# A change to a kernel

A Trainium2 kernel in raw Bass. Each change is traced through the code before it is run; then its result is given, and at the end why.

## The inputs

The reference program's inputs, by name, type and shape:

~~~text
x: float32 [16, 256, 256]
ctx_1024: float32 [16, 120, 256]
g_xattn: float32 [1]
g_ffn: float32 [1]
L0_xattn_pe: float32 [512, 64]
L0_xattn_W_in: float32 [256, 256]
L0_xattn_b_in: float32 [256]
L0_xattn_g_ln: float32 [256]
L0_xattn_beta_ln: float32 [256]
L0_xattn_Wp1: float32 [64, 320]
L0_xattn_bp1: float32 [320]
L0_xattn_Wp2: float32 [320, 256]
L0_xattn_bp2: float32 [256]
L0_xattn_a: float32 [1]
L0_xattn_g1: float32 [256]
L0_xattn_be1: float32 [256]
L0_xattn_W1a: float32 [256, 512]
L0_xattn_b1a: float32 [512]
L0_xattn_W1b: float32 [512, 256]
L0_xattn_b1b: float32 [256]
L0_xattn_g2: float32 [256]
L0_xattn_be2: float32 [256]
L0_xattn_W2a: float32 [256, 512]
L0_xattn_b2a: float32 [512]
L0_xattn_W2b: float32 [512, 256]
L0_xattn_b2b: float32 [256]
L0_ffn_Wm: float32 [256, 256]
L0_ffn_bm: float32 [256]
L0_ffn_expert_emb: float32 [32, 16]
L0_ffn_W1: float32 [16, 32, 128]
L0_ffn_b1: float32 [16, 128]
L0_ffn_W2: float32 [16, 128, 32]
L0_ffn_b2: float32 [16, 32]
L0_ffn_Wo: float32 [256, 256]
L0_ffn_bo: float32 [256]
~~~

## The kernel

This version passes the check below. Parts that the changes do not touch are left out, as marked.

~~~python
import itertools
from contextlib import ExitStack
import numpy as np
import concourse.bass as bass
from concourse import mybir
ALU = mybir.AluOpType
ACT = mybir.ActivationFunctionType
AX = mybir.AxisListType
F32 = mybir.dt.float32
F16 = mybir.dt.float16
NB = 8
NC = 32
CH = 8
L = 316
K2 = 60
SL = CH * 256
TR = 5
SC = 64.0
EPS = 1e-5
BIG = -1e30
NH = 3
N = 256
C_G1, C_BE1, C_B1A, C_G2, C_BE2, C_B2A, C_BM = 0, 2, 4, 8, 10, 12, 16
C_BP1, C_BP2, C_A, C_GX, C_GF, C_B2 = 18, 21, 23, 24, 25, 26
C_N = 42
R_BIN, R_GLN, R_BLN, R_B1B, R_B2B, R_BO = range(6)
THREE = ("hh", "hl", "lh")
UPTO = {1: 3, 2: 7, 3: 11, 4: 15, 5: 19, 6: 23, 7: 27, 8: 32}
ROUTE = (1, 2, 3, 5, 6, 8, 9, 11, 12, 14, 15, 17, 18, 19)
WT_AT = {32 * b - 11: b for b in range(1, NB)}
LG_AT, EXP_AT = 26, 28
def turn2(b):
    return 8 if b == 0 else 7 + 2 * b
def turn3(b):
    return 10 + 2 * b if b < 7 else 23
def chunks(s):
    return range(UPTO.get(s - 1, 0), UPTO.get(s, 0))
def transposer_uses():
    out = [("conv", NC - 1, 0), ("flip", NC - 1, 0)]
    for s in range(NB):
        out += [("turn", turn2(s), k) for k in range(2)]
        if s >= 2:
            out += [("head", s - 2, g) for g in range(2)]
        if s >= 1:
            out += [("turn", turn3(s - 1), k) for k in range(2)]
    out += [("wt", 0, 0), ("head", 6, 0), ("head", 6, 1), ("turn", 23, 0), ("turn", 23, 1), ("head", 7, 0), ("head", 7, 1)]
    return out
def output_uses():
    out = []
    for n in range(N + 1):
        if n in WT_AT:
            out.append(("wt", WT_AT[n]))
        if n == LG_AT:
            out.append(("lg", 7))
        if n >= 1:
            out.append(("down", n - 1))
        if n >= 32 and n % 32 in (4, 7, 10, 13):
            out.append(("fin", 4 * (n // 32 - 1) + (n % 32 - 4) // 3))
    return out + [("fin", 28 + t) for t in range(4)]
def flamingo_kernel(nc, xd, ctxT, peT, wp1, wp2, win, w1a, w1b, w2a, w2b, wm, wo,
                    ew1, ew2, eb, cols, rows, ident, ramp, tvec, ones, out):
    with ExitStack() as ctx:
        def sb(name, cols_, dt=F32):
            return ctx.enter_context(nc.sbuf_tensor(name, [128, cols_], dt))
        def sem(name):
            return ctx.enter_context(nc.semaphore(name))
        XR = sb("XR", 8192)
        DC = sb("DC", 8192)
        RA = sb("RA", 16384)
        WK = sb("WK", 11264)
        W1 = {h: sb("W1" + h, 2048, F16) for h in "hl"}
        W2 = {h: sb("W2" + h, 2048, F16) for h in "hl"}
        WM = {h: sb("WM" + h, 512, F16) for h in "hl"}
        WO = {h: sb("WO" + h, 512, F16) for h in "hl"}
        EB = {h: sb("EB" + h, 64, F16) for h in "hl"}
        EW1 = sb("EW1", 2048, F16)
        EW2 = sb("EW2", 512)
        CV = sb("CV", C_N)
        BR = sb("BR", 512, F16)
        RB = sb("RB", 256)
        ON = sb("ON", 128, F16)
        ID = sb("ID", 128)
        RMP = sb("RMP", 512)
        SM = sb("SM", 512)
        PT = ctx.enter_context(nc.psum_tensor("PT", [128, 1024], F32))
        PA = ctx.enter_context(nc.psum_tensor("PA", [128, 2048], F32))
        PB = ctx.enter_context(nc.psum_tensor("PB", [128, 1024], F32))
        wpd = nc.dram_tensor("wpd", [2, 2, 256 * L], F16, kind="Internal")
        wtd = nc.dram_tensor("wtd", [NB, 128, 512], F32, kind="Internal")
        RZ = W2["l"][:, 0:1536].bitcast(F32)
        RVS = WK[0:33, 10240:10752]
        GX, GF, GXS, GFS = SM[:, 2:3], SM[:, 3:4], SM[:, 4:5], SM[:, 5:6]
        XS = [WK[:, 1024 * i:1024 * i + 1024] for i in range(2)]
        hid = RA[:, 2112:3648]
        wnd = RA[:, 3648:4160]
        whf = RA[:, 4160:6688].rearrange("p (k a n) -> p k a n", k=2, a=2)[:, :, :, 0:L]
        whs = {h: RA[:, 6688 + 632 * i:6688 + 632 * (i + 1)].bitcast(F16).rearrange("p (k a n) -> p k a n", k=2, a=2)
               for i, h in enumerate("hl")}
        ZH = RA[:, 10240:12288].bitcast(F16).rearrange("p (b d) -> p b d", b=16)
        ZL = RA[:, 12288:14336].bitcast(F16).rearrange("p (b d) -> p b d", b=16)
# ... lines 101 to 105 left out
        XN = WK[:, 2048:3072]
        XT = [{h: WK[:, 3072 + 1024 * i + 512 * j:3072 + 1024 * i + 512 * j + 512].bitcast(F16)
               for j, h in enumerate("hl")} for i in range(2)]
        XF = [WK[:, 5120 + 512 * k:5632 + 512 * k] for k in range(2)]
        S = {h: WK[:, 6144 + 1024 * j:6144 + 1024 * j + 1024].bitcast(F16) for j, h in enumerate("hl")}
        SF = [WK[:, 8192 + 512 * i:8192 + 512 * i + 512] for i in range(4)]
        SMX = WK[:, 10240:11264]
        CO = [RMP, EW2]
        WSP = DC
        DC4 = DC[:, :].rearrange("p (b h d) -> p h d b", b=16, h=2)
        CS, CF = PT[:, 0:512], PT[:, 512:1024]
        TS = RA[:, :].bitcast(F16).rearrange("p (h n) -> p h n", h=8)
        SXB = W1["l"][:, :].bitcast(F32)
        RQ, RF, WH = SXB[:, 0:512], SXB[:, 512:1024], SMX[:, 512:1024]
        rm, rs_, rm2, rr, rm0 = (SM[:, 320 + 32 * i:352 + 32 * i] for i in range(5))
        HB = [WK[:, 2048 * i:2048 * i + 2048] for i in range(NH)]
        WB = [W1["h"][:, :].bitcast(F32), DC[:, 0:1024], W2["h"][:, :].bitcast(F32), W2["l"][:, :].bitcast(F32)]
        PR = [WK[:, 7168:7680], WK[:, 7680:8192], SMX[:, 0:512]]
        AC = [WK[:, 8192 + 512 * i:8192 + 512 * i + 512] for i in range(2)]
        CM = {h: WK[:, 9216 + 512 * j:9216 + 512 * j + 512].bitcast(F16) for j, h in enumerate("hl")}
        OB = [WK[:, 6144 + 512 * i:6144 + 512 * i + 512] for i in range(2)]
        PRE = [PA[:, 0:1024], PA[:, 1024:2048], PT[:, :]]
        pt_list = transposer_uses()
        pt_at = {u: i for i, u in enumerate(pt_list)}
        po_list = output_uses()
        po_at = {u: i for i, u in enumerate(po_list)}
        def pt(kind, i, k):
            if kind == "turn" and i < NB:
                return PA[:, 512 * k:512 * k + 512]
            i = pt_at[kind, i, k] % 2
            return PT[:, 512 * i:512 * i + 512]
        def po(*use):
            i = po_at[use] % 2
            return PB[:, 512 * i:512 * i + 512]
        def row(i):
            return RZ[:, 256 * i:256 * i + 256]
        def col(i):
            return CV[:, i:i + 1]
        def slot(c):
            return RA[:, (c % TR) * SL:(c % TR + 1) * SL].bitcast(F16)
        def heads_of(b):
            return {h: WSP[:, 1024 * b + 512 * j:1024 * b + 512 * j + 512].bitcast(F16) for j, h in enumerate("hl")}
        def ranked(b):
            return WSP[:, 1024 * b + 512:1024 * b + 1024]
        def weighed(b):
            return WSP[:, 1024 * b:1024 * b + 512]
        def iteration(n):
            return n // 32, n // 16 % 2, n % 16
        l_x = [[sem(f"l_x{k}{i}") for i in range(2)] for k in range(2)]
        l_h, l_cv, l_w1a, l_h2, l_id, l_z = (sem("l_" + n) for n in ("h", "cv", "w1a", "h2", "id", "z"))
        l_rv, l_w1, l_w2, l_w3, l_one, l_bo = (sem("l_" + n) for n in ("rv", "w1", "w2", "w3", "one", "bo"))
        s_wp = sem("s_wp")
        l_T = [sem(f"l_T{i}") for i in range(TR)]
        s_ts = [sem(f"s_ts{b}") for b in range(NB)]
        s_out = [sem(f"s_out{u}") for u in range(2)]
        s_wt = [sem(f"s_wt{b}") for b in range(NB)]
        l_wb = [sem(f"l_wb{i}") for i in range(4)]
        p_hid, p_tap, p_ctx, p_turn, p_l1, p_l2 = (sem("p_" + n) for n in ("hid", "tap", "ctx", "turn", "l1", "l2"))
        p_conv, p_flip, p_head, p_lg, p_wt = (sem("p_" + n) for n in ("conv", "flip", "head", "lg", "wt"))
        p_up, p_down, p_fin = (sem("p_" + n) for n in ("up", "down", "fin"))
        a_tanh, a_w1h, a_hid, a_ea, a_wnd, a_br = (sem("a_" + n) for n in ("tanh", "w1h", "hid", "ea", "wnd", "br"))
        a_zn, a_zh, a_w2h, a_wm, a_wo, a_eb, a_ew = (sem("a_" + n) for n in ("zn", "zh", "w2h", "wm", "wo", "eb", "ew"))
        a_hi, a_turn, a_silu, a_co, a_hh, a_head = (sem("a_" + n) for n in ("hi", "turn", "silu", "co", "hh", "head"))
        a_exp, a_wt, a_gelu = (sem("a_" + n) for n in ("exp", "wt", "gelu"))
        v_gs, v_w1l, v_ea, v_tap, v_whs, v_ctx = (sem("v_" + n) for n in ("gs", "w1l", "ea", "tap", "whs", "ctx"))
        v_zst, v_zag, v_zep, v_znm, v_zn, v_zgb = (sem("v_" + n) for n in ("zst", "zag", "zep", "znm", "zn", "zgb"))
        v_zl, v_dc, v_x0, v_cs = (sem("v_" + n) for n in ("zl", "dc", "x0", "cs"))
        v_rv, v_br, v_w2l, v_wm, v_wo, v_eb, v_ew = (sem("v_" + n) for n in ("rv", "br", "w2l", "wm", "wo", "eb", "ew"))
        v_st, v_ag, v_ep, v_nm = (sem("v_" + n) for n in ("st", "ag", "ep", "nm"))
        v_out, v_gate, v_sum, v_max, v_rd, v_rt = (sem("v_" + n) for n in ("out", "gate", "sum", "max", "rd", "rt"))
        v_mul, v_cm, v_fin, v_wt = (sem("v_" + n) for n in ("mul", "cm", "fin", "wt"))
        g_half, g_zero, g_one, g_zpow, g_pow = (sem("g_" + n) for n in ("half", "zero", "one", "zpow", "pow"))
        g_lo, g_slo, g_gate, g_hlo = (sem("g_" + n) for n in ("lo", "slo", "gate", "hlo"))
        g_bo, g_xo, g_ac, g_cm = (sem("g_" + n) for n in ("bo", "xo", "ac", "cm"))
        def pt_freed(kind, i, k):
            return {"turn": (a_turn, 2 * i + k + 1), "conv": (a_co, i + 1), "flip": (v_dc, i + 1),
                    "head": (a_head, 2 * i + k + 1), "wt": (a_wt, 1)}[kind]
        def po_freed(kind, i):
            return {"down": (v_mul, i + 1), "fin": (v_fin, i + 1), "wt": (v_wt, i), "lg": (v_rd, i + 1)}[kind]
        def xt_freed(t):
            if t < 8:
                return p_l1, 4 * t + 4
            for b in range(NB):
                if t == turn2(b):
                    return p_l1, 4 * (8 + b) + 4
                if t == turn3(b):
                    return p_head, 2 * b + 2
        def gated(b):
            return (v_gate, b + 1) if b < 2 else (g_gate, b - 1)
        def summed(n):
            b, g, e = iteration(n)
            return (g_ac, 15 * (n // 16) + e) if e else (v_mul, n + 1)
        def ew_mixed():
            return v_ew, 2
        def sync_program(sp):
            def load_x(key, b):
                sp.dma_start(XS[b % 2].rearrange("p (t n) -> p t n", t=4),
                             xd[512 * b:512 * b + 512, :].rearrange("(t p) n -> p t n", p=128)).then_inc(l_x[key][b % 2], 16)
            def load_T(c):
                if c < TR:
                    sp.wait_ge(s_wp, 64)
                else:
                    sp.wait_ge(p_conv, c - TR + 1)
                for a in range(2):
                    for i in range(2):
                        src = bass.AP(tensor=wpd, offset=(2 * a + i) * 256 * L + c * CH * L, ap=[[1, K2], [L, CH], [1, 256]])
                        sp.dma_start(slot(c)[a * K2:(a + 1) * K2, i * SL:(i + 1) * SL].rearrange("p (d n) -> p d n", n=256),
                                     src).then_inc(l_T[c % TR], 16)
            def by_part(w):
                return w.rearrange("(k p) n -> p k n", p=128)
# ... lines 216 to 229 left out
            sp.dma_start(XR[:, 1024:2048], by_part(w1b)).then_inc(l_w1, 16)
            for i, h in enumerate("hl"):
                sp.wait_ge(v_whs, i + 1)
                for a in range(2):
# ... lines 234 to 261 left out
            sp.dma_start(EW2[:, :], ew2).then_inc(l_w3, 16)
            sp.dma_start(RMP[:, :], ramp).then_inc(l_w3, 16)
            def spread_heads(b):
                ht = heads_of(b)
                sp.wait_ge(a_hh, 2 * b + 2)
                sp.wait_ge(g_hlo, 2 * b + 2)
                for q in range(4):
                    for r in range(3):
                        sp.dma_start(TS[32 * r:32 * r + 32, q:8:4, 512 * b:512 * b + 512],
                                     ht["hhl"[r]][32 * q:32 * q + 32, :].rearrange("p (g n) -> p g n", g=2)).then_inc(s_ts[b], 16)
            for s in range(NB):
                if s >= 1 and s + 1 < NB:
                    sp.wait_ge(v_out, 8 + s)
                    load_x(1, s + 1)
                if s >= 2:
                    spread_heads(s - 2)
            spread_heads(6)
            def keep_weights(b):
                sp.wait_ge(*((v_wt, b) if b else (a_wt, 1)))
                sp.dma_start(wtd.ap()[b, :, :], weighed(b)).then_inc(s_wt[b], 16)
            def spread_weights(m):
                b, g, e = iteration(2 * m)
                if m >= 4:
                    sp.wait_ge(v_mul, 2 * m - 6)
                if e == 0 and g == 0:
                    sp.wait_ge(s_wt[b], 16)
                for q in range(4):
                    src = bass.AP(tensor=wtd, offset=(128 * b + 32 * q + 16 * g + e) * 512, ap=[[0, 32], [512, 2], [1, 512]])
                    sp.dma_start(WB[m % 4][32 * q:32 * q + 32, :].rearrange("p (e n) -> p e n", e=2), src).then_inc(l_wb[m % 4], 16)
            def store(b, u):
                sp.wait_ge(v_fin, 4 * b + 2 * u + 2)
                r0 = 512 * b + 256 * u
                sp.dma_start(out[r0:r0 + 256, :].rearrange("(t p) n -> p t n", p=128),
                             OB[u].rearrange("p (t n) -> p t n", t=2)).then_inc(s_out[u], 16)
            keep_weights(0)
            for m in range(4):
                spread_weights(m)
            spread_heads(7)
            for n in range(0, N, 2):
                if n // 2 + 4 < N // 2:
                    spread_weights(n // 2 + 4)
                if n % 32 == 22 and n // 32 + 1 < NB:
                    keep_weights(n // 32 + 1)
                if n >= 32 and n % 32 in (8, 14):
                    store(n // 32 - 1, n % 32 // 14)
            for u in range(2):
                store(NB - 1, u)
            for u in range(2):
                sp.wait_ge(s_out[u], 16 * NB)
        def tensor_program(pe):
            def take_pt(*use):
                i = pt_at[use]
                if i >= 2:
                    pe.wait_ge(*pt_freed(*pt_list[i - 2]))
                return pt(*use)
            def take_po(*use):
                i = po_at[use]
                if i >= 2:
                    pe.wait_ge(*po_freed(*po_list[i - 2]))
                return po(*use)
            def taps_hidden():
                pe.wait_ge(l_h, 32)
                for n in range(3):
                    m = 128 if n < 2 else 64
                    pe.matmul(PA[0:m, 512 * n:512 * n + 512], RA[0:64, 512 + 128 * n:512 + 128 * n + m], RA[0:64, 0:512],
                              start=True, stop=True).then_inc(p_hid, 1)
            def taps(d):
                pe.wait_ge(a_hid, 3)
                pe.wait_ge(l_h2, 48)
                for k in range(3):
                    m = 128 if k < 2 else 64
                    a = pe.matmul(PB[:, 512 * d:512 * d + 512], RA[0:m, 832 + 256 * k + 128 * d:832 + 256 * k + 128 * d + 128],
                                  hid[0:m, 512 * k:512 * k + 512], start=(k == 0), stop=(k == 2))
                a.then_inc(p_tap, 1)
            def context(p):
                q0 = 2 * (p % 2)
                pe.wait_ge(l_z, 48)
                if p < 2:
                    pe.wait_ge(a_hid, 3)
                else:
                    pe.wait_ge(v_ctx, p - 1)
                for b in range(4):
                    bb = 4 * p + b
                    for k in range(2):
                        a = pe.matmul(PA[0:120, 512 * q0 + 256 * b:512 * q0 + 256 * b + 256],
                                      DC[:, 1920 * k + 120 * bb:1920 * k + 120 * bb + 120],
                                      XR[:, 7168 + 256 * k:7168 + 256 * k + 256], start=(k == 0), stop=(k == 1))
                a.then_inc(p_ctx, 1)
            def turn(t, src):
                for k in range(2):
                    if t >= NB:
                        bank = take_pt("turn", t, k)
                    else:
                        bank = pt("turn", t, k)
                        if t:
                            pe.wait_ge(a_silu, 4 * (t - 1) + k + 1)
                    for i in range(4):
                        a = pe.transpose(bank[:, 128 * i:128 * i + 128], src[:, 256 * i + 128 * k:256 * i + 128 * k + 128], ID[:, :])
                    a.then_inc(p_turn, 1)
            def layer1(j, t, w):
# ... lines 362 to 364 left out
                for n in range(4):
                    pa = PA[:, 512 * n:512 * n + 512]
                    if j and (n > 1 or j >= NB):
                        pe.wait_ge(a_silu, 4 * (j - 1) + n + 1)
                    for i, (k, (a, b)) in enumerate((k, ab) for k in range(2) for ab in THREE):
# ... lines 370 to 372 left out
            def layer2(j, w):
                pe.wait_ge(g_slo, 4 * j + 4)
                for t in range(4):
                    o = PB[:, 256 * t:256 * t + 256]
                    pe.matmul(o, ON[0:33, :], BR[0:33, 256 * (j // NB):256 * (j // NB) + 256], start=True, stop=False)
                    for i, (k, (a, b)) in enumerate((k, ab) for k in range(4) for ab in THREE):
                        m = pe.matmul(o, S[b][:, 512 * k + 128 * t:512 * k + 128 * t + 128],
                                      w[a][:, 1024 + 256 * k:1024 + 256 * k + 256],
                                      start=False, stop=(i == 11))
                m.then_inc(p_l2, 1)
# ... lines 383 to 396 left out
            def flip(c):
                if c:
                    pe.wait_ge(v_dc, c)
                pe.wait_ge(a_co, c + 1)
                for h in range(2):
                    for i in range(2):
                        m = pe.transpose(CF[:, 256 * h + 128 * i:256 * h + 128 * i + 128],
                                         CO[c % 2][:, 256 * i + 128 * h:256 * i + 128 * h + 128], ID[:, :])
                m.then_inc(p_flip, 1)
            def convs(s):
                for c in chunks(s):
                    conv(c)
                    if c:
                        flip(c - 1)
            def heads(b):
                t = turn3(b)
                xt = XT[t % 2]
                pe.wait_ge(a_hi, 2 * t + 2)
                pe.wait_ge(g_lo, 2 * t + 2)
                for g in range(2):
                    bank = take_pt("head", b, g)
                    for i, (k, (a, bb)) in enumerate((k, ab) for k in range(2) for ab in THREE):
                        m = pe.matmul(bank, WM[a][:, 256 * k + 128 * g:256 * k + 128 * g + 128], xt[bb][:, 512 * k:512 * k + 512],
                                      start=(i == 0), stop=(i == 5))
                    m.then_inc(p_head, 1)
            def logits(b, p):
                ht = heads_of(b)
                pe.wait_ge(a_hh, 2 * b + 2)
                pe.wait_ge(g_hlo, 2 * b + 2)
                for t in range(4):
                    for g in range(2):
                        for j, (a, bb) in enumerate(THREE):
                            m = pe.matmul(p[:, 128 * t:128 * t + 128].rearrange("p (q g e) -> p q g e", q=4, g=2)[:, :, g, :],
                                          ht[bb][:, 512 * g + 128 * t:512 * g + 128 * t + 128], EB[a][:, :],
                                          start=(j == 0), stop=(j == 2))
                m.then_inc(p_lg, 1)
            def weights_turned(b, bank):
                pe.wait_ge(v_rt, 14 * b + 14)
                for t in range(4):
                    m = pe.transpose(bank[:, 128 * t:128 * t + 128], WH[:, 128 * t:128 * t + 128], ID[:, :])
                m.then_inc(p_wt, 1)
# ... lines 438 to 448 left out
            for s in range(1, NB + 1):
# ... lines 450 to 452 left out
                if s == 1:
# ... lines 454 to 456 left out
                    pe.wait_ge(g_one, 1)
                else:
                    pe.wait_ge(v_out, s - 1)
                layer2(s - 1, W1)
# ... lines 461 to 484 left out
                        pe.wait_ge(v_eb, 1)
                    pe.wait_ge(v_out, 8 + s)
                    logits(s - 2, PB[:, 0:512])
                if s >= 1:
                    pe.wait_ge(v_nm, turn3(s - 1) + 1)
                    turn(turn3(s - 1), WSP[:, 1024 * (s - 1):1024 * s])
            def up(k):
                n, p = divmod(k, 2)
                b, g, e = iteration(n)
                if k >= 3:
                    pe.wait_ge(a_gelu, k - 2)
                elif k == 2:
                    pe.wait_ge(a_head, 16)
                if p == 0 and g == 0 and e == 0:
                    pe.wait_ge(s_ts[b], 192)
                if k == 0:
                    pe.wait_ge(l_one, 16)
                    pe.wait_ge(l_w3, 32)
                    pe.wait_ge(a_ew, 2)
                    pe.wait_ge(a_silu, 64)
                for q in range(2):
                    h = 4 * g + 2 * p + q
                    for j in range(4):
                        m = pe.matmul(PRE[k % 3][32 * j:32 * j + 32, 512 * q:512 * q + 512],
                                      EW1[0:98, 128 * e + 32 * j:128 * e + 32 * j + 32],
                                      TS[0:98, h, 512 * b:512 * b + 512], start=True, stop=True)
                m.then_inc(p_up, 1)
            def down(n):
                b, g, e = iteration(n)
                hb = HB[n % NH]
                o = take_po("down", n)
                if n >= N - 2:
                    pe.wait_ge(a_gelu, 2 * n + 2)
                for q in range(4):
                    m = pe.matmul(o[32 * q:32 * q + 32, :], EW2[:, 32 * e:32 * e + 32], hb[:, 512 * q:512 * q + 512],
                                  start=True, stop=True)
                m.then_inc(p_down, 1)
            def finish(b, t):
                pf = take_po("fin", 4 * b + t)[:, 0:256]
                pe.wait_ge(g_cm, 2 * b + 2)
                for i, (g, (a, bb)) in enumerate((g, ab) for g in range(2) for ab in THREE):
                    m = pe.matmul(pf, CM[bb][:, 512 * g + 128 * t:512 * g + 128 * t + 128], WO[a][:, 256 * g:256 * g + 256],
                                  start=(i == 0), stop=(i == 5))
                m.then_inc(p_fin, 1)
            pe.wait_ge(v_out, 15)
            pe.wait_ge(v_rd, 6)
            layer2(15, W2)
            weights_turned(0, take_pt("wt", 0, 0))
            heads(6)
            up(0)
            up(1)
            pe.wait_ge(v_nm, turn3(7) + 1)
            turn(23, WSP[:, 7168:8192])
            pe.wait_ge(v_out, 16)
            logits(6, PB[:, 0:512])
            heads(7)
            pe.wait_ge(v_rd, 7)
            pe.wait_ge(v_wo, 1)
            for n in range(N + 1):
                if n in WT_AT:
                    weights_turned(WT_AT[n], take_po("wt", WT_AT[n]))
                if n == LG_AT:
                    logits(7, take_po("lg", 7))
                if n + 1 < N:
                    up(2 * n + 2)
                if n >= 1:
                    down(n - 1)
                if n + 1 < N:
                    up(2 * n + 3)
                if n >= 32 and n % 32 in (4, 7, 10, 13):
                    finish(n // 32 - 1, (n % 32 - 4) // 3)
            for t in range(4):
                finish(NB - 1, t)
        def vector_program(ve):
            def split_lo(w, hi, lo, done):
                ve.scalar_tensor_tensor(out=lo, in0=w, scalar=SC, in1=hi, op0=ALU.mult, op1=ALU.subtract).then_inc(done, 1)
            def place(i):
                o = 160 + 48 * (i % 3)
                return SM[:, o:o + 24], SM[:, o + 24:o + 32], SM[:, o + 32:o + 36]
            def norm_stats(i, src):
                sm, mv, rs = place(i)
                for t in range(4):
                    a = ve.bn_stats(sm[:, 6 * t:6 * t + 6], src[:, 256 * t:256 * t + 256])
                a.then_inc(v_st, 1)
            def norm_aggr(i):
                sm, mv, rs = place(i)
                ve.wait_ge(v_st, i + 1)
                for t in range(4):
                    a = ve.bn_aggr(mv[:, 2 * t:2 * t + 2], sm[:, 6 * t:6 * t + 6])
                a.then_inc(v_ag, 1)
            def norm_eps(i):
                sm, mv, rs = place(i)
                ve.wait_ge(v_ag, i + 1)
                ve.tensor_scalar(rs, mv[:, 1:8:2], EPS, None, ALU.add).then_inc(v_ep, 1)
            def apply(src, dst, mv, rs, done):
                for t in range(4):
                    a = ve.tensor_scalar(dst[:, 256 * t:256 * t + 256], src[:, 256 * t:256 * t + 256],
                                         mv[:, 2 * t:2 * t + 1], rs[:, t:t + 1], ALU.subtract, ALU.mult)
                a.then_inc(done, 1)
            def norm_apply(i, src, dst):
                sm, mv, rs = place(i)
                ve.wait_ge(g_pow, i + 1)
                apply(src, dst, mv, rs, v_nm)
            def first_norm(b):
                o = 160 + 48 * (b % 3)
                mv, rs = SM[:, o + 24:o + 32], SM[:, o + 32:o + 40]
                ve.wait_ge(l_x[0][b % 2], 16 * (b // 2 + 1))
                norm_stats(b, XS[b % 2])
                norm_aggr(b)
                ve.wait_ge(v_ag, b + 1)
                ve.tensor_scalar(rs[:, 0:4], mv[:, 1:8:2], EPS, None, ALU.add)
                ve.tensor_scalar(rs[:, 4:8], mv[:, 1:8:2], 1.0 + EPS, EPS * EPS, ALU.mult, ALU.add).then_inc(v_ep, 1)
            def normed_twice(b):
                o = 160 + 48 * (b % 3)
                ve.wait_ge(g_pow, b + 1)
                if b:
                    ve.wait_ge(p_turn, 2 * b)
                apply(XS[b % 2], XN, SM[:, o + 24:o + 32], SM[:, o + 36:o + 40], v_nm)
            def normed_once(b):
                o = 160 + 48 * (b % 3)
                if b == 2:
                    ve.wait_ge(v_br, 1)
                apply(XS[b % 2], XN0[b % 3], SM[:, o + 24:o + 32], SM[:, o + 32:o + 36], v_x0)
            def gated_norm(b, step):
# ... lines 609 to 614 left out
                elif step == 2:
                    norm_eps(i)
                else:
                    ve.wait_ge(p_turn, 2 * turn2(b - 1) + 2 if b else 16)
                    norm_apply(i, src, XN)
            def third_norm(b, step):
# ... lines 621 to 626 left out
                elif step == 2:
                    norm_eps(i)
                else:
                    norm_apply(i, src, WSP[:, 1024 * b:1024 * b + 1024])
            def taps(d):
                ve.wait_ge(p_tap, d + 1)
                if d == 0:
                    ve.wait_ge(a_wnd, 1)
                    ve.wait_ge(g_zero, 1)
                for a in range(2):
                    m = ve.scalar_tensor_tensor(
                        out=whf[:, d, a, 59 + a:315 + a], in0=PB[:, 512 * d + a:512 * d + 512:2],
                        scalar=CV[:, C_BP2 + d:C_BP2 + d + 1], in1=wnd[:, a:512:2], op0=ALU.add, op1=ALU.mult)
                m.then_inc(v_tap, 1)
            def context(p):
# ... lines 642 to 648 left out
                for b in range(4):
                    bb = 4 * p + b
                    a = ve.bn_stats(zst[0:120, 6 * bb:6 * bb + 6], zf[0:120, 256 * bb:256 * bb + 256])
                a.then_inc(v_zst, 1)
            def context_affine(u):
                c0, c1 = 64 * u, 64 * u + 64
                for n, (i, o) in enumerate(((R_GLN, ALU.mult), (R_BLN, ALU.add))):
                    if n:
                        ve.wait_ge(v_zgb, 2 * u + 1)
                    ve.tensor_tensor(zf3[:, :, c0:c1], zf3[:, :, c0:c1],
                                     row(i)[0:120, c0:c1].unsqueeze(1).broadcast_to([120, 16, 64]), o).then_inc(v_zgb, 1)
            def context_lo(u):
                c0, c1 = 64 * u, 64 * u + 64
                ve.wait_ge(a_zh, u + 1)
                ve.tensor_tensor(ZL[0:120, :, c0:c1], zf3[:, :, c0:c1], ZH[0:120, :, c0:c1], ALU.subtract).then_inc(v_zl, 1)
            def conv_out(c):
                ve.wait_ge(p_flip, c + 1)
                if c == 0:
                    ve.wait_ge(v_zl, 4)
                ve.tensor_scalar(DC4[:, :, CH * c:CH * c + CH, :],
                                 CF.rearrange("p (h d b) -> p h d b", h=2, b=32)[:, :, :, 0:16],
                                 1.0 / SC, None, ALU.mult).then_inc(v_dc, 1)
            def convs_out(s):
                for c in chunks(s):
                    if c:
                        conv_out(c - 1)
# ... lines 675 to 690 left out
            def gate(b):
                xr = XR[:, 1024 * b:1024 * b + 1024]
                ve.wait_ge(v_out, b + 1)
                ve.wait_ge(v_dc, NC)
                ve.tensor_tensor(xr, xr, DC[:, 1024 * b:1024 * b + 1024], ALU.mult).then_inc(v_gate, 1)
            def second_sum(b):
                xs = XS[b % 2]
                ve.wait_ge(l_x[1][b % 2], 16 * (b // 2 + 1))
                ve.scalar_tensor_tensor(out=xs, in0=XR[:, 1024 * b:1024 * b + 1024], scalar=GX, in1=xs,
                                        op0=ALU.mult, op1=ALU.add).then_inc(v_sum, 1)
            def second_out(b):
                ve.wait_ge(p_l2, 9 + b)
                ve.wait_ge(v_sum, b + 1)
                ve.scalar_tensor_tensor(out=XR[:, 1024 * b:1024 * b + 1024], in0=PB[:, :], scalar=GXS, in1=XS[b % 2],
                                        op0=ALU.mult, op1=ALU.add).then_inc(v_out, 1)
            def g16(ap):
                return ap.rearrange("p (a e) -> p a e", e=16)
            def b16(ap):
                return ap.unsqueeze(2).broadcast_to([128, 32, 16])
            def less_max(b, p):
                ve.wait_ge(p_lg, b + 1)
                ve.tensor_reduce(rm0, g16(p), AX.X, ALU.max).then_inc(v_max, 1)
                ve.wait_ge(v_max, b + 1)
                ve.wait_ge(s_ts[b], 192)
                ve.tensor_tensor(g16(ranked(b)), g16(p), b16(rm0), ALU.subtract).then_inc(v_rd, 1)
            def route(b, i):
                v, RD, RX = 14 * b, ranked(b), weighed(b)
                if i == 0:
                    ve.wait_ge(v_rd, b + 1)
                    if b:
                        ve.wait_ge(v_rt, v)
                    else:
                        ve.wait_ge(l_w3, 32)
                    m = ve.scalar_tensor_tensor(out=RQ, in0=RD, scalar=0.0, in1=RMP[:, :], op0=ALU.is_equal, op1=ALU.mult)
                elif i == 1:
                    ve.wait_ge(v_rt, v + 1)
                    m = ve.tensor_reduce(rm2, g16(RQ), AX.X, ALU.max)
                elif i == 2:
                    ve.wait_ge(v_rt, v + 2)
                    m = ve.tensor_tensor(g16(RF), g16(RQ), b16(rm2), ALU.is_equal)
                elif i == 3:
                    ve.wait_ge(v_rt, v + 3)
                    m = ve.scalar_tensor_tensor(out=RQ, in0=RF, scalar=BIG, in1=RD, op0=ALU.mult, op1=ALU.add)
                elif i == 4:
                    ve.wait_ge(v_rt, v + 4)
                    m = ve.tensor_reduce(rm, g16(RQ), AX.X, ALU.max)
                elif i == 5:
                    ve.wait_ge(a_exp, b + 1)
                    m = ve.tensor_reduce(rs_, g16(RX), AX.X, ALU.add)
                elif i == 6:
                    ve.wait_ge(v_rt, v + 5)
                    m = ve.tensor_tensor(g16(RQ), g16(RQ), b16(rm), ALU.is_equal)
                elif i == 7:
                    ve.wait_ge(v_rt, v + 6)
                    m = ve.reciprocal(rr, rs_)
                elif i == 8:
                    ve.wait_ge(v_rt, v + 7)
                    m = ve.tensor_tensor(RQ, RQ, RMP[:, :], ALU.mult)
                elif i == 9:
                    ve.wait_ge(v_rt, v + 8)
                    m = ve.tensor_tensor(g16(RX), g16(RX), b16(rr), ALU.mult)
                elif i == 10:
                    ve.wait_ge(v_rt, v + 9)
                    m = ve.tensor_reduce(rm2, g16(RQ), AX.X, ALU.max)
                elif i == 11:
                    ve.wait_ge(v_rt, v + 11)
                    m = ve.tensor_tensor(g16(RQ), g16(RQ), b16(rm2), ALU.is_equal)
                elif i == 12:
                    ve.wait_ge(v_rt, v + 12)
                    m = ve.tensor_tensor(RF, RF, RQ, ALU.add)
                else:
                    ve.wait_ge(v_rt, v + 13)
                    if b:
                        ve.wait_ge(p_wt, b)
                    m = ve.tensor_tensor(WH, RX, RF, ALU.mult)
                m.then_inc(v_rt, 1)
# ... lines 767 to 789 left out
            ve.wait_ge(v_zst, 4)
            for bb in range(16):
                a = ve.bn_aggr(zmv[0:120, 2 * bb:2 * bb + 2], zst[0:120, 6 * bb:6 * bb + 6])
            a.then_inc(v_zag, 1)
            ve.wait_ge(v_zag, 1)
# ... lines 795 to 798 left out
            ve.scalar_tensor_tensor(out=nm[0:120], in0=zmv[0:120, 0:32:2], scalar=-1.0, in1=zr[0:120],
                                    op0=ALU.mult, op1=ALU.mult).then_inc(v_znm, 1)
            for bb in range(8, 16):
                a = ve.tensor_scalar(zf[0:120, 256 * bb:256 * bb + 256], zf[0:120, 256 * bb:256 * bb + 256],
                                     zmv[0:120, 2 * bb:2 * bb + 1], zr[0:120, bb:bb + 1], ALU.subtract, ALU.mult)
            a.then_inc(v_zn, 1)
            normed_twice(1)
# ... lines 806 to 823 left out
            for s in range(2, NB + 1):
# ... lines 825 to 829 left out
                if s == 4:
                    ve.wait_ge(a_wm, 1)
                    split_lo(XR[:, 4096:4608], WM["h"][:, :], WM["l"][:, :], v_wm)
                    ve.wait_ge(a_wo, 1)
                    split_lo(XR[:, 4608:5120], WO["h"][:, :], WO["l"][:, :], v_wo)
                if s == 5:
                    ve.wait_ge(a_eb, 1)
# ... lines 837 to 853 left out
            for s in range(NB):
                if s >= 1:
                    second_out(s - 1)
                r = iter({6: range(7), 7: range(7, 14)}.get(s, ()))
                third = iter(range(4) if s else ())
                gn = iter(range(4) if s + 1 < NB else ())
                for ch in "llnlrnnrlrnerrrr":
                    if ch == "r":
                        for i in itertools.islice(r, 1):
                            route(0, i)
                    elif ch == "l":
                        for i in itertools.islice(third, 1):
                            third_norm(s - 1, i)
                    elif ch == "n":
                        for i in itertools.islice(gn, 1):
                            gated_norm(s + 1, i)
                    elif s >= 2:
                        less_max(s - 2, PB[:, 0:512])
                second_sum(s)
            second_out(7)
            for i in range(3):
                third_norm(7, i)
            third_norm(7, 3)
            less_max(6, PB[:, 0:512])
            def down(n):
                b, g, e = iteration(n)
                dst = PR[n % 3] if e else AC[g]
                ve.wait_ge(p_down, n + 1)
                if n % 2 == 0:
                    ve.wait_ge(l_wb[n // 2 % 4], 64 * (n // 8 + 1))
                if n == 0:
                    ve.wait_ge(g_hlo, 16)
                    ve.wait_ge(g_lo, 48)
                if e == 0 and b:
                    ve.wait_ge(g_cm, 2 * (b - 1) + g + 1)
                elif e and n > 3:
                    m = n - 3 if (n - 3) % 16 else n - 4
                    ve.wait_ge(*summed(m))
                ve.scalar_tensor_tensor(out=dst, in0=po("down", n), scalar=col(C_B2 + e),
                                        in1=WB[n // 2 % 4][:, 512 * (n % 2):512 * (n % 2) + 512],
                                        op0=ALU.add, op1=ALU.mult).then_inc(v_mul, 1)
                if e == 15:
                    ve.wait_ge(*summed(n))
                    if g == 0 and b:
                        ve.wait_ge(p_fin, 4 * b)
                    ve.tensor_copy(CM["h"][:, 512 * g:512 * g + 512], AC[g]).then_inc(v_cm, 1)
            def weights(b, bank):
                ve.wait_ge(p_wt, b + 1)
                ve.tensor_copy(weighed(b), bank).then_inc(v_wt, 1)
            def finish(b, t):
                u = t // 2
                ve.wait_ge(p_fin, 4 * b + t + 1)
                ve.wait_ge(g_xo, 4 * b + t + 1)
                if t % 2 == 0 and b:
                    ve.wait_ge(s_out[u], 16 * b)
                ve.scalar_tensor_tensor(
                    out=OB[u][:, 256 * (t % 2):256 * (t % 2) + 256], in0=po("fin", 4 * b + t)[:, 0:256], scalar=GFS,
                    in1=XR[:, 1024 * b + 256 * t:1024 * b + 256 * t + 256], op0=ALU.mult, op1=ALU.add).then_inc(v_fin, 1)
            for n in range(N + 1):
                if n in WT_AT:
                    weights(WT_AT[n], po("wt", WT_AT[n]))
                if n == LG_AT:
                    less_max(7, po("lg", 7))
                if n >= 1:
                    down(n - 1)
                if n // 32 + 1 < NB and n % 32 in ROUTE:
                    route(n // 32 + 1, ROUTE.index(n % 32))
                if n >= 32 and n % 32 in (4, 7, 10, 13):
                    finish(n // 32 - 1, (n % 32 - 4) // 3)
            for t in range(4):
                finish(NB - 1, t)
        def scalar_program(ac):
            def split_hi(w, hi, done):
                ac.activation(hi, w, ACT.Copy, scale=SC).then_inc(done, 1)
            def turn(t, gcol, bcol):
                for k in range(2):
                    bank = pt("turn", t, k)
                    aff = dict(func=ACT.Copy) if gcol is None else dict(func=ACT.Identity, scale=col(gcol + k), bias=col(bcol + k))
                    ac.wait_ge(p_turn, 2 * t + k + 1)
                    if k == 0 and t >= 2:
                        ac.wait_ge(*xt_freed(t - 2))
                    ac.activation(XT[t % 2]["h"][:, 512 * k:512 * k + 512], bank, **aff).then_inc(a_hi, 1)
                    if t:
                        ac.wait_ge(g_lo, 2 * t + k - 1)
                    ac.activation(XF[k], bank, **aff).then_inc(a_turn, 1)
            def layer1(j, bcol):
                for n in range(4):
                    pa = PA[:, 512 * n:512 * n + 512]
                    ac.wait_ge(p_l1, 4 * j + n + 1)
                    if j and n == 0:
                        ac.wait_ge(p_l2, j)
                    ac.activation(S["h"][:, 512 * n:512 * n + 512], pa, ACT.Silu, scale=1.0 / SC, bias=col(bcol + n))
                    if j:
                        ac.wait_ge(g_slo, 4 * j + n - 3)
                    if j >= 10 and n >= 2:
                        ac.wait_ge(g_hlo, 2 * (j - 10) + n - 1)
                    ac.activation(SF[n], pa, ACT.Silu, scale=1.0 / SC, bias=col(bcol + n)).then_inc(a_silu, 1)
            def conv_sums(c):
                ac.wait_ge(p_conv, c + 1)
                if c >= 2:
                    ac.wait_ge(p_flip, c - 1)
                ac.activation(CO[c % 2][:, :], CS, ACT.Copy).then_inc(a_co, 1)
            def heads(b):
                ht = heads_of(b)
                for g in range(2):
                    bank = pt("head", b, g)
                    ac.wait_ge(p_head, 2 * b + g + 1)
                    ac.activation(ht["h"][:, 512 * g:512 * g + 512], bank, ACT.Identity, scale=1.0 / SC,
                                  bias=col(C_BM + g)).then_inc(a_hh, 1)
                    if b < 7:
                        ac.wait_ge(g_slo, 4 * min(9 + b, 15) + 3 + g)
                    else:
                        ac.wait_ge(g_hlo, 13 + g)
                    ac.activation(SF[2 + g], bank, ACT.Identity, scale=1.0 / SC, bias=col(C_BM + g)).then_inc(a_head, 1)
            def exp(b):
                ac.wait_ge(v_rd, b + 1)
                ac.activation(weighed(b), ranked(b), ACT.Exp, scale=1.0 / SC).then_inc(a_exp, 1)
            ac.wait_ge(l_cv, 16)
            ac.activation(SM[:, 2:4], CV[:, C_GX:C_GX + 2], ACT.Tanh).then_inc(a_tanh, 1)
            for n in range(3):
                m = 128 if n < 2 else 64
                ac.wait_ge(p_hid, n + 1)
                ac.activation(hid[0:m, 512 * n:512 * n + 512], PA[0:m, 512 * n:512 * n + 512], ACT.Silu,
# ... lines 977 to 990 left out
            ac.wait_ge(v_znm, 1)
            for bb in range(8):
                a = ac.activation(zf[0:120, 256 * bb:256 * bb + 256], zf[0:120, 256 * bb:256 * bb + 256], ACT.Identity,
                                  scale=zr[0:120, bb:bb + 1], bias=nm[0:120, bb:bb + 1])
            a.then_inc(a_zn, 1)
            def context_hi(u):
                ac.wait_ge(v_zgb, 2 * u + 2)
                ac.activation(ZH[0:120, :, 64 * u:64 * u + 64], zf3[:, :, 64 * u:64 * u + 64], ACT.Copy).then_inc(a_zh, 1)
# ... lines 999 to 1007 left out
            for s in range(2, NB + 1):
# ... lines 1009 to 1015 left out
                if s == 4:
                    split_hi(XR[:, 4096:4608], WM["h"][:, :], a_wm)
                    split_hi(XR[:, 4608:5120], WO["h"][:, :], a_wo)
                if s == 5:
                    split_hi(XR[:, 7680:7744], EB["h"][:, :], a_eb)
# ... lines 1021 to 1038 left out
            def gelu(k):
                n, p = divmod(k, 2)
                ac.wait_ge(p_up, k + 1)
                if k == 0:
                    ac.wait_ge(v_out, 16)
                elif k == 2:
                    ac.wait_ge(g_lo, 48)
                    ac.wait_ge(p_head, 16)
                ac.activation(HB[n % NH][:, 1024 * p:1024 * p + 1024], PRE[k % 3], ACT.Gelu, scale=1.0 / SC).then_inc(a_gelu, 1)
# ... lines 1048 to 1056 left out
            for n in range(N + 1):
                if n == EXP_AT:
                    exp(6)
                    exp(7)
# ... lines 1061 to 1063 left out
        def pool_program(po_):
            def power(i):
                o, n = 160 + 48 * (i % 3) + 32, 8 if i < NB else 4
                po_.wait_ge(v_ep, i + 1)
                po_.tensor_tensor(SM[:, o:o + n], SM[:, o:o + n], SM[:, 6:7].broadcast_to([128, n]), ALU.pow).then_inc(g_pow, 1)
            def turn_lo(t):
                for k in range(2):
                    hi, lo = (XT[t % 2][h][:, 512 * k:512 * k + 512] for h in "hl")
                    po_.wait_ge(a_turn, 2 * t + k + 1)
                    po_.tensor_tensor(lo, XF[k], hi, ALU.subtract).then_inc(g_lo, 1)
            def layer1_lo(j):
                for n in range(4):
                    sh, sl = (S[h][:, 512 * n:512 * n + 512] for h in "hl")
                    po_.wait_ge(a_silu, 4 * j + n + 1)
                    po_.tensor_tensor(sl, SF[n], sh, ALU.subtract).then_inc(g_slo, 1)
            def add_row(x):
                x = x.rearrange("p (t n) -> p t n", n=256)
                return po_.tensor_tensor(x, x, RB[:, :].unsqueeze(1).broadcast_to(list(x.shape)), ALU.add)
            def heads_lo(b):
                ht = heads_of(b)
                for g in range(2):
                    po_.wait_ge(a_head, 2 * b + g + 1)
                    po_.tensor_tensor(ht["l"][:, 512 * g:512 * g + 512], SF[2 + g], ht["h"][:, 512 * g:512 * g + 512],
                                      ALU.subtract).then_inc(g_hlo, 1)
            def gate(b):
                xr = XR[:, 1024 * b:1024 * b + 1024]
                po_.wait_ge(v_out, b + 1)
                po_.wait_ge(v_dc, NC)
                po_.tensor_tensor(xr, xr, DC[:, 1024 * b:1024 * b + 1024], ALU.mult).then_inc(g_gate, 1)
# ... lines 1093 to 1108 left out
                if s + 1 < NB:
                    power(s + 1)
                layer1_lo(s)
            power(turn2(0))
            for s in range(NB):
                turn_lo(turn2(s))
                if s >= 2:
                    heads_lo(s - 2)
                if s >= 1:
                    power(turn3(s - 1))
                if s + 1 < NB:
                    power(turn2(s + 1))
                layer1_lo(8 + s)
                if s + 2 < NB:
                    gate(s + 2)
                if s >= 1:
                    turn_lo(turn3(s - 1))
            heads_lo(6)
            power(turn3(7))
            turn_lo(23)
            heads_lo(7)
            for n in range(N + 1):
                if n == 2:
                    po_.wait_ge(l_bo, 16)
                    po_.wait_ge(a_tanh, 1)
                    po_.tensor_scalar(RB[:, :], RB[:, :], GF, None, ALU.mult).then_inc(g_bo, 1)
                if n < N and n % 32 in (14, 18, 22, 26):
                    b, t = n // 32, (n % 32 - 14) // 4
                    if n == 14:
                        po_.wait_ge(g_bo, 1)
                        po_.wait_ge(v_nm, 24)
                    add_row(XR[:, 1024 * b + 256 * t:1024 * b + 256 * t + 256]).then_inc(g_xo, 1)
                if n >= 1:
                    m = n - 1
                    b, g, e = iteration(m)
                    if e:
                        po_.wait_ge(v_mul, m + 1)
                        if e > 1:
                            po_.wait_ge(*summed(m - 1))
                        po_.tensor_tensor(AC[g], AC[g], PR[m % 3], ALU.add).then_inc(g_ac, 1)
                    if e == 15:
                        hi, lo = (CM[h][:, 512 * g:512 * g + 512] for h in "hl")
                        po_.wait_ge(v_cm, 2 * b + g + 1)
                        po_.tensor_tensor(lo, AC[g], hi, ALU.subtract).then_inc(g_cm, 1)
        block = ctx.enter_context(nc.Block())
        @block.tensor
        def _(eng):
            tensor_program(eng)
        @block.vector
        def _(eng):
            vector_program(eng)
        @block.scalar
        def _(eng):
            scalar_program(eng)
        @block.gpsimd
        def _(eng):
            pool_program(eng)
        @block.sync
        def _(eng):
            sync_program(eng)
def kernel(**inputs):
    import concourse.bacc as _bacc
    from concourse import mybir as _mybir
    from concourse.bass_utils import run_bass_kernel_spmd as _run
    a = {k: np.asarray(v) for k, v in inputs.items()}
    X, F = "L0_xattn_", "L0_ffn_"
    f32 = np.float32
    perm = [2 * (K2 - 1 - k) + par for par in range(2) for k in range(K2)]
    ctxT = a["ctx_1024"][:, perm, :].transpose(2, 0, 1).reshape(2, 128, 1920).transpose(1, 0, 2).reshape(128, 3840)
    def byp(v):
        return v.reshape(-1, 128).T
    bp1 = np.zeros((384,), f32)
    bp1[:320] = a[X + "bp1"]
    one = lambda v: np.broadcast_to(v.reshape(1, 1), (128, 1))
    cols = np.concatenate([
        byp(a[X + "g1"]), byp(a[X + "be1"]), byp(a[X + "b1a"]), byp(a[X + "g2"]), byp(a[X + "be2"]),
        byp(a[X + "b2a"]), byp(a[F + "bm"]), byp(bp1), byp(a[X + "bp2"]), one(a[X + "a"]),
        one(a["g_xattn"]), one(a["g_ffn"]), np.tile(a[F + "b2"].T, (4, 1))], axis=1)
    rows = np.broadcast_to(np.concatenate([
        a[X + "b_in"], a[X + "g_ln"], a[X + "beta_ln"], a[X + "b1b"], a[X + "b2b"], a[F + "bo"]])[None, :],
        (128, 6 * 256))
    eb = np.zeros((128, 64), f32)
    for q in range(4):
        eb[32 * q:32 * q + 32, 16 * q:16 * q + 16] = a[F + "expert_emb"]
    ew1 = np.concatenate([np.tile(a[F + "W1"].transpose(1, 0, 2).reshape(32, 2048), (3, 1)),
                          np.tile(a[F + "b1"].reshape(1, 2048), (2, 1))])
    ew2 = a[F + "W2"].transpose(1, 0, 2).reshape(128, 512)
    ramp = np.broadcast_to(np.tile(np.arange(16, 0, -1, dtype=f32), 32)[None, :], (128, 512))
# ... lines 1197 to 1206 left out
    for name, v in ins:
        v = np.ascontiguousarray(v)
        arrays[f"in_{name}"] = v
        args.append(nc.dram_tensor(f"in_{name}", v.shape, _mybir.dt.from_np(v.dtype), kind="ExternalInput").ap())
    args.append(nc.dram_tensor("out_0", (4096, 256), _mybir.dt.float32, kind="ExternalOutput").ap())
# ... lines 1212 to 1215 left out
~~~

## The check

Each version is built for the chip and then run in the instruction-level simulator with its race detector on. The run must end, and the outputs must be finite and agree with the reference within bounds. A version can fail by a data race, a semaphore race, a deadlock, NaN or inf, wrong values, a read of memory that it has not written, or a refusal by the build. The simulator fills memory that was never written with NaN and refuses most reads of bytes that still belong to an earlier tile. The race detector takes semaphore waits and drains, with what follows from them, as order. Queue order serves between TensorE's matmuls and transposes, except in the row-tile case below; on another engine it does not order a compute instruction's write after an earlier compute instruction's read, whatever the distance. It also counts as data races, when nothing orders them, two engines on one PSUM bank and 32-partition quadrant, reads included; two matmuls from different row tiles of one tiling mode into one bank and quadrant; and two Pool instructions in which different Q7 cores both read or both write the same 16 partitions, the cores being counted from each operand's start partition. A wait on an engine's compute instruction covers its earlier compute instructions. Most reads of SBUF or PSUM bytes last written under another tensor's name are refused, padding included.

## Change 1, to the kernel above

~~~diff
--- before.py
+++ after.py
@@ -26,9 +26,10 @@
 R_BIN, R_GLN, R_BLN, R_B1B, R_B2B, R_BO = range(6)
 THREE = ("hh", "hl", "lh")
 UPTO = {1: 3, 2: 7, 3: 11, 4: 15, 5: 19, 6: 23, 7: 27, 8: 32}
-ROUTE = (1, 2, 3, 5, 6, 8, 9, 11, 12, 14, 15, 17, 18, 19)
-WT_AT = {32 * b - 11: b for b in range(1, NB)}
-LG_AT, EXP_AT = 26, 28
+ROUTE = (1, 2, 3, 5, 6, 7, 8, 9, 11, 12, 13, 14, 15, 17)
+FIN = (4, 10, 22, 28)
+WT_AT = {32 * b - 13: b for b in range(1, NB)}
+LG_AT, EXP_AT = 25, 27
 def turn2(b):
     return 8 if b == 0 else 7 + 2 * b
 def turn3(b):
@@ -54,8 +55,8 @@
             out.append(("lg", 7))
         if n >= 1:
             out.append(("down", n - 1))
-        if n >= 32 and n % 32 in (4, 7, 10, 13):
-            out.append(("fin", 4 * (n // 32 - 1) + (n % 32 - 4) // 3))
+        if n >= 32 and n % 32 in FIN:
+            out.append(("fin", 4 * (n // 32 - 1) + FIN.index(n % 32)))
     return out + [("fin", 28 + t) for t in range(4)]
 def flamingo_kernel(nc, xd, ctxT, peT, wp1, wp2, win, w1a, w1b, w2a, w2b, wm, wo,
                     ew1, ew2, eb, cols, rows, ident, ramp, tvec, ones, out):
@@ -149,6 +150,8 @@
             return WSP[:, 1024 * b + 512:1024 * b + 1024]
         def weighed(b):
             return WSP[:, 1024 * b:1024 * b + 512]
+        def combined(b, g):
+            return WM if b % 2 and not g else {h: CM[h][:, 512 * g:512 * g + 512] for h in "hl"}
         def iteration(n):
             return n // 32, n // 16 % 2, n % 16
         l_x = [[sem(f"l_x{k}{i}") for i in range(2)] for k in range(2)]
@@ -300,10 +303,10 @@
             for n in range(0, N, 2):
                 if n // 2 + 4 < N // 2:
                     spread_weights(n // 2 + 4)
-                if n % 32 == 22 and n // 32 + 1 < NB:
+                if n % 32 == 20 and n // 32 + 1 < NB:
                     keep_weights(n // 32 + 1)
-                if n >= 32 and n % 32 in (8, 14):
-                    store(n // 32 - 1, n % 32 // 14)
+                if n >= 32 and n % 32 in (12, 30):
+                    store(n // 32 - 1, n % 32 // 30)
             for u in range(2):
                 store(NB - 1, u)
             for u in range(2):
@@ -523,7 +526,7 @@
                 pf = take_po("fin", 4 * b + t)[:, 0:256]
                 pe.wait_ge(g_cm, 2 * b + 2)
                 for i, (g, (a, bb)) in enumerate((g, ab) for g in range(2) for ab in THREE):
-                    m = pe.matmul(pf, CM[bb][:, 512 * g + 128 * t:512 * g + 128 * t + 128], WO[a][:, 256 * g:256 * g + 256],
+                    m = pe.matmul(pf, combined(b, g)[bb][:, 128 * t:128 * t + 128], WO[a][:, 256 * g:256 * g + 256],
                                   start=(i == 0), stop=(i == 5))
                 m.then_inc(p_fin, 1)
             pe.wait_ge(v_out, 15)
@@ -551,8 +554,8 @@
                     down(n - 1)
                 if n + 1 < N:
                     up(2 * n + 3)
-                if n >= 32 and n % 32 in (4, 7, 10, 13):
-                    finish(n // 32 - 1, (n % 32 - 4) // 3)
+                if n >= 32 and n % 32 in FIN:
+                    finish(n // 32 - 1, FIN.index(n % 32))
             for t in range(4):
                 finish(NB - 1, t)
         def vector_program(ve):
@@ -894,9 +897,9 @@
                                         op0=ALU.add, op1=ALU.mult).then_inc(v_mul, 1)
                 if e == 15:
                     ve.wait_ge(*summed(n))
-                    if g == 0 and b:
-                        ve.wait_ge(p_fin, 4 * b)
-                    ve.tensor_copy(CM["h"][:, 512 * g:512 * g + 512], AC[g]).then_inc(v_cm, 1)
+                    if b + g > 1:
+                        ve.wait_ge(p_fin, 4 * (b + g - 1))
+                    ve.tensor_copy(combined(b, g)["h"][:, :], AC[g]).then_inc(v_cm, 1)
             def weights(b, bank):
                 ve.wait_ge(p_wt, b + 1)
                 ve.tensor_copy(weighed(b), bank).then_inc(v_wt, 1)
@@ -918,8 +921,8 @@
                     down(n - 1)
                 if n // 32 + 1 < NB and n % 32 in ROUTE:
                     route(n // 32 + 1, ROUTE.index(n % 32))
-                if n >= 32 and n % 32 in (4, 7, 10, 13):
-                    finish(n // 32 - 1, (n % 32 - 4) // 3)
+                if n >= 32 and n % 32 in FIN:
+                    finish(n // 32 - 1, FIN.index(n % 32))
             for t in range(4):
                 finish(NB - 1, t)
         def scalar_program(ac):
@@ -1147,7 +1150,7 @@
                             po_.wait_ge(*summed(m - 1))
                         po_.tensor_tensor(AC[g], AC[g], PR[m % 3], ALU.add).then_inc(g_ac, 1)
                     if e == 15:
-                        hi, lo = (CM[h][:, 512 * g:512 * g + 512] for h in "hl")
+                        hi, lo = (combined(b, g)[h][:, :] for h in "hl")
                         po_.wait_ge(v_cm, 2 * b + g + 1)
                         po_.tensor_tensor(lo, AC[g], hi, ALU.subtract).then_inc(g_cm, 1)
         block = ctx.enter_context(nc.Block())
~~~

### Trace

1. Hunks in order.
 - Constants: `ROUTE` is retimed and still has 14 entries; new `FIN = (4, 10, 22, 28)`; `WT_AT` keys become 32b-13; `LG_AT, EXP_AT = 25, 27`.
 - `output_uses`: "fin" entries follow `FIN` (PB bank parity).
 - New `combined(b, g)`: SBUF `WM` for odd b with g=0, else half g of `CM`.
 - Sync: `keep_weights` at n%32==20; stores at 12 and 30 (`OB`, `s_out`, `v_fin`).
 - PE `finish` reads `combined`; the PE loop uses `FIN`.
 - Vector `down`: `p_fin` wait is now `4 * (b + g - 1)` if b+g>1, and the copy goes to `combined`.
 - Vector loop uses `FIN`.
 - Pool writes lo into `combined`.

2. PB order. `output_uses`, the PE loop and the vector loop must agree. In trip n the PE takes wt, lg, down(n-1), fin, the same order as the list. For n=36 the fin index is 4*0+0, at 42 it is 1, at 54 it is 2, at 60 it is 3; all three places use `FIN.index(n % 32)`. The last in-loop one is n=252, giving 4*6+3=27, and 28..31 follow after the loop. The bank of each use is `po_at[use] % 2` on both engines, so the shifted parity is shared. Reuse waits on `po_freed` of the entry two back: wt b gives `v_wt` b, and `weights` increments once for each b=1..7. lg gives `v_rd` 8, which comes after both reads of the bank by `less_max(7)`.

3. Route timing. For b=1 the steps run at n=1,2,3,5,6,7,8,9,11,12,13,14,15,17; `v_rt` goes 14 to 28. Does squeezing steps together lose an order? Every step waits on a count, not on distance: step 6 waits v+5 (step 4 wrote `rm`), step 7 waits v+6 (step 5 wrote `rs_`), step 8 waits v+7, step 11 waits v+11, step 13 waits v+13. Step 5 waits `a_exp` b+1 at n%32=7. The sites of exp(0..5) are left out. The printed loop places only exp(6) and exp(7) at trip 27, and their first consumer is route(6,5) at n=160+7. Since `exp(6)` waits only `v_rd` 7 and `exp(7)` waits `v_rd` 8, they need vector trip 25 and nothing later.

4. Can exp(7) at scalar trip 27 close a cycle? It needs `less_max(7)` at vector trip 25, which needs `logits(7)` at the start of PE trip 25. The PE before that has issued up to up(51), waiting `a_gelu` 49. gelu's exact placement is partly left out, but the distance from lg to exp is two trips, as before (26/28), and both sides shift by one. `less_max(7)` also waits `s_ts[7]` 192; sync issues `spread_heads(7)` before its main loop, after only m<4 spreads with no `v_mul` wait. No cycle is visible. exp(7) overwrites the "h" head of block 7 only after `v_rd` 8, hence after the logits' reads and the spreading DMAs.

5. Weight turning. PE trip 19 waits `v_rt` 28, produced at vector trip 17 after down(16), which the PE issued in trip 17. Step 13 for b=1 waits `p_wt` 1, given before the loop. For b=2 it waits `p_wt` 2, from trip 19. Block 7: route at 193..209, turned at 211. The vector copy into `weighed(b)` waits `p_wt` b+1, which follows all of route's reads through `v_rt`. Sync n=20: spread m=14 waits `v_mul` 22 (vector trip 22), then `keep_weights(1)` waits `v_wt` 1 (trip 19). The first use is m=16 at sync n=24, `s_wt[1]` 16. This order holds for every b.

6. `combined` lifetimes. CM half 0: written for b=0,2,4,6 at down(32b+15). WM: written for b=1,3,5,7. CM half 1: every b at down(32b+31). Finishes of b run at trips 32(b+1)+4, 10, 22, 28, so the b+1, g=0 copy (trip 32(b+1)+16) falls between t=1 and t=2. Does it destroy what t=2 reads? For b=0: the copy at n=47 goes to WM, while finish(0,2) reads CM half 0. For b=1: the copy at n=79 goes to CM half 0, while finish(1,2) reads WM. They are disjoint each time.

7. The waits for the overwrites. (0,0), (0,1), (1,0): none. (1,1): p_fin 4, all of block 0, whose t=3 is at PE trip 60, before vector trip 64. (2,0): p_fin 4, block 0 done, the last reader of CM half 0. (2,1): 8, with finish(1,3) at trip 92 and the copy at trip 96. (3,0): 8, block 1 was the last reader of WM. (7,0): 24, block 5; (7,1): 28, finish(6,3) at PE trip 252, copy at trip 256. Each count matches the last reader, and each is reached by a PE trip earlier than the waiting vector trip, so there is no deadlock.

8. First write of WM with no `p_fin` wait: (1,0) at n=47. Prior readers on the PE are `heads(b)`, the last being heads(7) before the loop. The vector engine has passed `ve.wait_ge(p_down, n + 1)`, here 48, and down(47) is queued after heads(7); the check says a wait covers the engine's earlier instructions. Pool writes `WM["l"]` only after `v_cm` 3, so it inherits that order. The setup writers were scalar `split_hi` (vector waited `a_wm`) and vector `split_lo`, which heads must follow; the PE's `v_wm` wait is in left-out lines. As for types, `WM[h]` is F16 [128, 512], the same shape as a CM half. `[:, :]` works on both tensor and AP, and its bytes are written under WM's own name.

9. hi/lo ordering. Pool reads hi after `v_cm` 2b+g+1, which counts copies whatever the destination. The next vector overwrite of that hi is later than `g_cm` 2(b-1)+g+1, waited at e==0, which covers the pool's read. PE `finish` waits `g_cm` 2b+2, the pool's last subtract for b, issued in pool trip 32(b+1). The PE at +4 waits on no later count of `g_cm` than that.

10. Stores. store(0,0) at sync n=44: `v_fin` 2, from vector trip 42. The spread in the same trip (m=26) already needs `v_mul` 46, so it blocks nothing. store(0,1) at n=62 waits `v_fin` 4 (trip 60); the next spread, m=36, is needed at down(72). `n % 32 // 30` gives 0 and 1. OB reuse: finish(1,0) at trip 68 waits `s_out[0]` 16, finish(1,2) at trip 86 waits `s_out[1]` 16, both issued long before. The last in-loop one is store(6,1) at n=254, `v_fin` 28 from trip 252; the tail then reaches 16*8 on each.

11. Residual inputs: finish(b,t) waits `g_xo` 4b+t+1, added within block b; later finishes only relax it. AC, PR and WB guards are unchanged.

12. Weighing: no fault was found in the printed lines. The riskiest new access is the vector write into `WM["h"]` at n=47 with no `p_fin` wait; it is closed by `ve.wait_ge(p_down, n + 1)`, with down(47) queued behind heads(7). The next riskiest is the halved wait, closed by `ve.wait_ge(p_fin, 4 * (b + g - 1))` together with the WM/CM alternation. The forecast is a pass, with the remaining doubt in the left-out scalar lines.

Verdict before the run: it passes the check (chance of passing: 91 in 100).

### Result

The version passed the check.

## Why change 1 passed

A near version deadlocked:

~~~text
DeadlockException: Deadlock detected!
simulate(): machine quiescent with 54 timeline(s) still parked — deadlock:
  core 0 I-10149: parked on SemWait { wait: SyncWait { sync_type: semaphore, id: 154, ant_name: Some("p_wt"), wait_mode: sem_ge_imm, wait_value: Some(2), wait_reg: None }, receive_overhead_ns: 7 }
  core 0 I-12130: parked on SemWait { wait: SyncWait { sync_type: semaphore, id: 155, ant_name: Some("p_up"), wait_mode: sem_ge_imm, wait_value: Some(37), wait_reg: None }, receive_overhead_ns: 8 }
[cut]
~~~

From that version to this one:

~~~diff
--- before.py
+++ after.py
@@ -29,5 +29,5 @@
 ROUTE = (1, 2, 3, 5, 6, 7, 8, 9, 11, 12, 13, 14, 15, 17)
 FIN = (4, 10, 22, 28)
-WT_AT = {32 * b - 15: b for b in range(1, NB)}
+WT_AT = {32 * b - 13: b for b in range(1, NB)}
 LG_AT, EXP_AT = 25, 27
 def turn2(b):
@@ -304,5 +304,5 @@
                 if n // 2 + 4 < N // 2:
                     spread_weights(n // 2 + 4)
-                if n % 32 == 18 and n // 32 + 1 < NB:
+                if n % 32 == 20 and n // 32 + 1 < NB:
                     keep_weights(n // 32 + 1)
                 if n >= 32 and n % 32 in (12, 30):
~~~

The place most easily broken is the gap between the last entry of `ROUTE` (17) and `WT_AT`. In a vector trip, `weights(WT_AT[n], ...)` comes before `route(...)`, and the PE also runs `weights_turned` at the head of its trip.

In the near version, `WT_AT = {32 * b - 15: ...}` puts block 1 at trip 17. The PE then waits `pe.wait_ge(v_rt, 14 * b + 14)`, that is 28. The 28th increment is `route(1, 13)`, later in vector trip 17. The vector engine first stops in `weights(1, ...)` at `ve.wait_ge(p_wt, b + 1)`, that is 2, which only that PE transpose gives. The message shows `p_wt` at 2. `p_up` at 37 fits too: `up(36)` follows the transpose in PE trip 17, and `gelu(36)` waits for it. The PE's own wait is in the cut part, so its `v_rt` 28 is likely.

With `32 * b - 13`, the turn is at trip 19. `route(1, 13)` at vector trip 17 needs from the PE only `down(16)`, issued in PE trip 17, and `p_wt` 1, given before the loop. The earlier kernel kept the same gap, 19 to 21.

The deciding rule comes from the code: each queue issues in program order, so a wait must not precede its own cause. The `combined` alternation holds through `ve.wait_ge(p_fin, 4 * (b + g - 1))`.

On a chip. No chip run of this version is shown, and a pass in the simulator leaves that open.

The trace in hindsight. The forecast was right. Step 5 decided it: "PE trip 19 waits `v_rt` 28, produced at vector trip 17 after down(16)"; it did not mention that `weights` precedes `route` within a trip. Steps 6 to 8 close the buffer swap. Step 12 is false in "the halved wait": at g=0 the count goes from 4b to 4(b-1), one block less, for example 28 to 24 at b=7; it is halved only at b=2. The sites of exp(0..5) and gelu (steps 3, 4) and the PE's `v_wm` wait (step 8) rested on left-out lines; the pass settles these for the simulator.

To carry over. When producer and consumer steps of a software pipeline are moved to new trips, compare the last producing trip with the consuming trip on every queue, and if they coincide check the order of calls inside the trip.
